# A change to a kernel

A Trainium2 kernel in Tile for eight cores. Each change is traced through the code before it is run; then its result is given, and at the end why.

## The inputs

From the reference program:

~~~python
kernel_name = 'mk_adaln_d1_jaxref_r2_dcf314'
~~~

The reference program's inputs, by name, type and shape, before any split over the cores:

~~~text
L0_attn_x: bfloat16 [2, 4096, 512]
L0_attn_x_r: bfloat16 [1, 1, 512]
L0_attn_x_w: bfloat16 [1, 1, 512]
L0_attn_x_k: bfloat16 [1, 1, 512]
L0_attn_x_v: bfloat16 [1, 1, 512]
L0_attn_x_a: bfloat16 [1, 1, 512]
L0_attn_x_g: bfloat16 [1, 1, 512]
L0_attn_W_r: bfloat16 [512, 512]
L0_attn_W_w: bfloat16 [512, 512]
L0_attn_W_k: bfloat16 [512, 512]
L0_attn_W_v: bfloat16 [512, 512]
L0_attn_W_a: bfloat16 [512, 512]
L0_attn_W_g: bfloat16 [512, 512]
L0_attn_W_out: bfloat16 [512, 512]
L0_attn_b_out: bfloat16 [512]
L0_attn_gn_w: bfloat16 [512]
L0_attn_gn_b: bfloat16 [512]
L0_ffn_W1: bfloat16 [512, 2048]
L0_ffn_b1: bfloat16 [2048]
L0_ffn_W2: bfloat16 [2048, 512]
L0_ffn_b2: bfloat16 [512]
L0_c: bfloat16 [2, 512]
L0_wmod: bfloat16 [512, 3072]
~~~

## The kernel

This version passes the check below. Parts that the changes do not touch are left out, as marked.

~~~python
import ml_dtypes
import numpy as np
import concourse.bass as bass
from concourse import mybir
from concourse.libnrt import ArmIdentity
from concourse.kernels.custom_comms.operand import get_peer_info
BF = mybir.dt.bfloat16
F32 = mybir.dt.float32
ALU = mybir.AluOpType
ACT = mybir.ActivationFunctionType
ENG = mybir.EngineType
GROUPS = [list(range(8))]
ALL = ("core_a", "core_b", "hbm")
LN_EPS = 1e-5
GN_EPS = 0.00064
ORDER = ["w", "k", "a", "v", "r", "g"]
def input_shard_spec():
    spec = {f"L0_attn_W_{j}": (("core_a", "core_b"), None) for j in ORDER}
    spec["L0_attn_W_out"] = (ALL, None)
    spec["L0_wmod"] = (None, ALL)
    return spec
def _tables():
# ... lines 23 to 38 left out
def kernel(tc, ins, outs):
# ... lines 40 to 44 left out
    V, S, G, T, SP = nc.vector, nc.scalar, nc.gpsimd, nc.tensor, nc.sync
# ... lines 46 to 50 left out
    with tc.sbuf_pool(name="per", bufs=1) as per, \
# ... lines 52 to 56 left out
        xt = per.tile([128, 8, 512], BF, name="xt")
        WTo = per.tile([128, 8, 4, 64], BF, name="WTo")
        W1 = per.tile([128, 4, 2048], BF, name="W1")
        W2 = per.tile([128, 16, 512], BF, name="W2")
        cst = per.tile([128, 512], BF, name="cst")
        ident, Cm, Bm, ones = (cst[:, i * 128:(i + 1) * 128] for i in range(4))
        tb = per.tile([128, 101], F32, name="tb")
        vec = per.tile([128, 48], F32, name="vec")
        modc = per.tile([128, 24], F32, name="modc")
        rows = per.tile([128, 2, 512], BF, name="rows")
        epsl = per.tile([128, 3], F32, name="epsl")
        for i, e in enumerate((LN_EPS, GN_EPS, 512 * LN_EPS)):
            V.memset(epsl[:, i:i + 1], e)
        dec = mid.tile([128, 4, 1024], F32, name="dec")
        Pp = mid.tile([128, 4, 1024], BF, name="Pp")
        ak = mid.tile([128, 4, 1024], BF, name="ak")
        rT = mid.tile([128, 4, 1024], BF, name="rT")
        gT = mid.tile([128, 4, 1024], BF, name="gT")
        pay = mid.tile([128, 8], F32, name="pay")
        ev = mid.tile([128, 8, 8], F32, name="ev")
        carry = mid.tile([128, 32], F32, name="carry")
        zero1 = mid.tile([128, 1], F32, name="zero1")
        V.memset(zero1[:], 0.0)
        zeros = zero1[:, 0:1].to_broadcast([128, 512])
        Cc = mid.tile([128, 4, 128], BF, name="Cc")
        Dp = mid.tile([128, 4, 8], F32, name="Dp")
        Ep = mid.tile([128, 4, 8], F32, name="Ep")
        with tc.sbuf_pool(name="early", bufs=1) as early, \
                tc.sbuf_pool(name="rot", bufs=2) as rot:
            WT = [early.tile([128, 8, 4, 128], BF, name=f"WT{j}") for j in range(3)] + [WTo]
            hT = early.tile([128, 4, 1032], BF, name="hT")
            xxT = early.tile([128, 4, 1024], BF, name="xxT")
            c8 = early.tile([8, 128], BF, name="c8")
            vr = early.tile([48, 128], BF, name="vr")
            wm = early.tile([128, 4, 384], BF, name="wm")
            xh = early.tile([1, 512], BF, name="xh")
            wsl = [early.tile([128, 512], BF, name=f"wsl{i}") for i in range(7)]
            def vrow(q, lo, hi, name):
                t = ins[name]
                src = t[:].rearrange("(c p) -> c p", p=128) if len(t.shape) == 1 else \
                    t[:, :, :].rearrange("a b (c p) -> (a b c) p", p=128)
                q.dma_start(out=vr[lo:hi, :], in_=src)
# ... lines 99 to 109 left out
            for n, j in enumerate(ORDER):
                vrow(SP if n % 2 else G, 4 * n, 4 * n + 4, f"L0_attn_x_{j}")
            vrow(G, 24, 28, "L0_attn_gn_w")
            vrow(G, 28, 32, "L0_attn_gn_b")
            vrow(SP, 32, 48, "L0_ffn_b1")
            cc_f = early.tile([128, 8], F32, name="cc_f")
            sg = early.tile([128, 8], F32, name="sg")
            scb = early.tile([128, 2, 4], BF, name="scb")
            mpay = early.tile([128, 6], F32, name="mpay")
            mrec = early.tile([128, 8, 6], F32, name="mrec")
            wpay = [early.tile([128, 4, 128 if j < 3 else 64], BF, name=f"wpay{j}") for j in range(4)]
            idm = early.tile([128, 2, 128], BF, name="idm")
            st = early.tile([128, 9, 6], F32, name="st")
            mv = early.tile([128, 9, 2], F32, name="mv")
            rstd = early.tile([128, 9], F32, name="rstd")
            xnh = early.tile([1, 512], BF, name="xnh")
            hh = early.tile([128, 4], F32, name="hh")
            sa, ca1, sb, cb1 = (modc[:, 4 * i:4 * i + 4] for i in (0, 1, 3, 4))
            mixc = lambda n, c: vec[:, 4 * n + c:4 * n + c + 1]
            def stats(t):
                V.bn_stats(st[:, t, :], xt[:, t, :])
            def aggr(ts):
                for t in ts:
                    V.bn_aggr(mv[:, t, :], st[:, t, :])
            def rstds(lo, hi):
                S.activation(rstd[:, lo:hi], mv[:, lo:hi, 1], ACT.Abs_reciprocal_sqrt, bias=epsl[:, 0:1])
            def normalized(t):
                xn = rot.tile([128, 512], BF, name="xn", bufs=4)
                V.tensor_scalar(out=xn[:], in0=xt[:, t, :], scalar1=mv[:, t, 0:1], scalar2=rstd[:, t:t + 1],
                                op0=ALU.subtract, op1=ALU.mult)
                return xn
            def turned(tps, t, xn):
                for c in range(4):
                    T.transpose(tps[c // 2][:, c % 2, t % 4 * 128:(t % 4 + 1) * 128], xn[:, c * 128:(c + 1) * 128], ident)
            def modulated(hf, tps):
                for c in range(4):
                    S.activation(hT[:, c, 8 + hf * 512:520 + hf * 512], tps[c // 2][:, c % 2, :], ACT.Identity,
                                 scale=ca1[:, c:c + 1], bias=sa[:, c:c + 1])
            def wblock(i):
                tp = pmm.tile([128, 4, 128], F32, name="mm")
                for ic in range(4):
                    for k in range(2):
                        T.matmul(tp[:, ic, :], lhsT=wsl[2 * i + k][:, ic * 128:(ic + 1) * 128], rhs=idm[:, k, :],
                                 start=(k == 0), stop=(k == 1))
                S.activation(wpay[i][:], tp[:], ACT.Copy)
            def lw(n, ic, oc):
                return WT[n // 2][:, 2 * oc + n % 2, ic, :]
            def scaled(n, hf, eng):
                mix = rot.tile([128, 4, 512], BF, name="mix", bufs=6)
                for c in range(4):
                    eng.tensor_scalar(out=mix[:, c, :], in0=xxT[:, c, half(hf)], scalar1=mixc(n, c), scalar2=0.0,
                                      op0=ALU.mult, op1=ALU.add)
                return mix
            def scaling(n, hf):
                mix = rot.tile([128, 4, 512], BF, name="mix", bufs=6)
                def piece(c):
                    S.activation(mix[:, c, :], xxT[:, c, half(hf)], ACT.Identity, scale=mixc(n, c))
                return mix, piece
            def summed(mix, hf, eng):
                hs = slice(8 + hf * 512, 520 + hf * 512)
                if eng is V:
                    V.tensor_tensor(out=mix[:], in0=mix[:], in1=hT[:, :, hs], op=ALU.add)
                else:
                    for c in range(4):
                        eng.tensor_tensor(out=mix[:, c, :], in0=mix[:, c, :], in1=hT[:, c, hs], op=ALU.add)
            def mixed0(hf):
                hs = slice(8 + hf * 512, 520 + hf * 512)
                mix = rot.tile([128, 4, 512], BF, name="mix", bufs=6)
                def diff(c):
                    V.tensor_tensor(out=xxT[:, c, half(hf)], in0=hT[:, c, 7 + hf * 512:519 + hf * 512], in1=hT[:, c, hs],
                                    op=ALU.subtract)
# ... lines 181 to 192 left out
            def product(n, mix, oc):
                ps = pmm.tile([128, 512], F32, name="mm")
                for ic in range(4):
                    T.matmul(ps[:], lhsT=lw(n, ic, oc), rhs=mix[:, ic, :], start=(ic == 0), stop=(ic == 3))
                return ps
            def products(n, mix, done, between=lambda oc: None):
                if n == 0:
                    pss = [pmm.tile([128, 512], F32, name="mm") for _ in range(4)]
                    for c in range(4):
                        for oc in range(4):
                            T.matmul(pss[oc][:], lhsT=lw(n, c, oc), rhs=mix[:, c, :], start=(c == 0), stop=(c == 3))
                    for oc in range(4):
                        done(oc, pss[oc])
                        between(oc)
                    return
                for oc in range(4):
                    done(oc, product(n, mix, oc))
                    between(oc)
            def half(hf):
                return slice(hf * 512, (hf + 1) * 512)
            def w_sig(hf):
                return lambda oc, ps: S.activation(dec[:, oc, half(hf)], ps[:], ACT.Sigmoid, scale=-1.0)
            def w_scan(hf, ocs=range(4)):
                for oc in ocs:
                    V.tensor_tensor_scan(out=Pp[:, oc, half(hf)], data0=dec[:, oc, half(hf)], data1=zeros,
                                         initial=1.0 if hf == 0 else Pp[:, oc, 511:512], op0=ALU.mult, op1=ALU.add)
            def k_tanh(hf):
                return lambda oc, ps: S.activation(ak[:, oc, half(hf)], ps[:], ACT.Tanh)
            al = [rT[:, :, half(hf)] for hf in range(2)]
            def a_sig(hf):
                return lambda oc, ps: S.activation(al[hf][:, oc, :], ps[:], ACT.Sigmoid)
            def a_mult(hf):
                V.tensor_tensor(out=ak[:, :, half(hf)], in0=ak[:, :, half(hf)], in1=al[hf], op=ALU.mult)
            def v_copy(hf):
                return lambda oc, ps: S.activation(al[hf][:, oc, :], ps[:], ACT.Copy)
            def v_scan(hf):
                for oc in range(4):
                    u = rot.tile([128, 512], BF, name="u")
                    V.tensor_tensor(out=u[:], in0=al[hf][:, oc, :], in1=ak[:, oc, half(hf)], op=ALU.mult)
                    V.tensor_tensor_scan(out=ak[:, oc, half(hf)], data0=dec[:, oc, half(hf)], data1=u[:],
                                         initial=0.0 if hf == 0 else ak[:, oc, 511:512], op0=ALU.mult, op1=ALU.add)
            def g_sig(hf):
                return lambda oc, ps: S.activation(gT[:, oc, half(hf)], ps[:], ACT.Sigmoid)
            def r_sig(hf):
                return lambda oc, ps: S.activation(rT[:, oc, half(hf)], ps[:], ACT.Sigmoid)
            def r_mult(hf, ocs):
                q = slice(ocs[0], ocs[-1] + 1)
                V.tensor_tensor(out=ak[:, q, half(hf)], in0=ak[:, q, half(hf)], in1=rT[:, q, half(hf)], op=ALU.mult)
                V.tensor_tensor(out=Pp[:, q, half(hf)], in0=Pp[:, q, half(hf)], in1=rT[:, q, half(hf)], op=ALU.mult)
            sgn = early.tile([128, 2, 4], F32, name="sgn")
            mag = early.tile([128, 2, 4], F32, name="mag")
            dg = gT[:, 0, :].rearrange("p (q n) -> p q n", q=8)
            gab = early.tile([128, 512], BF, name="gab")
            bo = early.tile([128, 512], BF, name="bo")
            b2 = early.tile([128, 512], BF, name="b2")
            gbb2 = per.tile([128, 512], F32, name="gbb2")
            def gate_columns():
                for k, i in ((0, 2), (1, 5)):
                    V.tensor_scalar(out=sgn[:, k, :], in0=modc[:, 4 * i:4 * i + 4], scalar1=0.0, scalar2=2.0,
                                    op0=ALU.is_ge, op1=ALU.mult)
                    V.scalar_tensor_tensor(out=mag[:, k, :], in0=modc[:, 4 * i:4 * i + 4], scalar=-1.0,
                                           in1=modc[:, 4 * i:4 * i + 4], op0=ALU.mult, op1=ALU.max)
                V.tensor_scalar(out=modc[:, 16:20], in0=modc[:, 16:20], scalar1=512 ** 0.5, scalar2=None, op0=ALU.mult)
                V.tensor_scalar(out=mag[:], in0=mag[:], scalar1=0.25, scalar2=None, op0=ALU.max)
                V.scalar_tensor_tensor(out=mag[:].rearrange("p k c -> p (k c)"), in0=sgn[:].rearrange("p k c -> p (k c)"),
                                       scalar=-1.0, in1=mag[:].rearrange("p k c -> p (k c)"), op0=ALU.add, op1=ALU.mult)
            def gate_diagonals():
                for q in range(8):
                    G.tensor_scalar(out=dg[:, q, :], in0=ident, scalar1=mag[:, q // 4, q % 4:q % 4 + 1], scalar2=0.0,
                                    op0=ALU.mult, op1=ALU.add)
            def gate_rows():
                for k in range(2):
                    pr = pgn.tile([128, 512], F32, name="cen")
                    T.matmul(pr[:], lhsT=ones, rhs=dg[:, 4 * k:4 * k + 4, :].rearrange("p c n -> p (c n)"), start=True, stop=True)
                    S.activation(rows[:, k, :], pr[:], ACT.Copy)
            def gated_bias():
                G.tensor_tensor(out=gab[:], in0=rows[:, 0, :], in1=bo[:], op=ALU.mult)
            def gated_x(ts):
                for t in ts:
                    G.tensor_tensor(out=xt[:, t, :], in0=xt[:, t, :], in1=gab[:], op=ALU.add)
            def bank(pool):
                return pool.tile([128, 512], F32, name="cen" if pool is pgn else "tp" if pool is ptp else "mm")
            def gn_front(hf, c, pool):
                sl = half(hf)
                cen = bank(pool)
                T.matmul(cen[:], lhsT=Cm, rhs=ak[:, c, sl], start=True, stop=False)
                T.matmul(cen[:], lhsT=Cc[:, c, :], rhs=Pp[:, c, sl], start=False, stop=True)
                sq = gnp.tile([128, 512], BF, name="sq", bufs=3)
                S.activation(sq[:], cen[:], ACT.Square)
                wcen = gnp.tile([128, 512], BF, name="wcen", bufs=4)
                V.tensor_scalar(out=wcen[:], in0=cen[:], scalar1=vec[:, 24 + c:25 + c], scalar2=None, op0=ALU.mult)
                return wcen, sq
            def gn_var(f, pool):
                var = bank(pool)
                T.matmul(var[:], lhsT=Bm, rhs=f[1][:], start=True, stop=True)
                return var
            def gn_rstd(var):
                rs = gnp.tile([128, 512], BF, name="rs", bufs=3)
                S.activation(rs[:], var[:], ACT.Abs_reciprocal_sqrt, bias=epsl[:, 1:2])
                return rs
            def gn_gate(hf, c, f, rs):
                wcen = f[0]
                V.tensor_tensor(out=wcen[:], in0=wcen[:], in1=rs[:], op=ALU.mult)
                V.scalar_tensor_tensor(out=gT[:, c, half(hf)], in0=wcen[:], scalar=vec[:, 28 + c:29 + c],
                                       in1=gT[:, c, half(hf)], op0=ALU.add, op1=ALU.mult)
            x1s = [dec[:, 2 * hf:2 * hf + 2, :].rearrange("p a (b f) -> p (a b) f", f=512) for hf in range(2)]
            h2s = [rT[:, :, half(hf)] for hf in range(2)]
            sms = [per.tile([128, 4], F32, name=f"sm{hf}") for hf in range(2)]
            vss = [per.tile([128, 4], F32, name=f"vs{hf}") for hf in range(2)]
            def out_mm(t, pool):
                ps = bank(pool)
                for ic in range(4):
                    T.matmul(ps[:], lhsT=gT[:, ic, t * 128:(t + 1) * 128], rhs=WTo[:, :, ic, :],
                             start=(ic == 0), stop=(ic == 3))
                return ps
            def out_x1(t, ps):
                hf, tq = t // 4, t % 4
                x1, sm, vs = x1s[hf], sms[hf], vss[hf]
                V.scalar_tensor_tensor(out=x1[:, tq, :], in0=ps[:], scalar=1.0, in1=xt[:, t, :], op0=ALU.mult, op1=ALU.add,
                                       accum_out=sm[:, tq:tq + 1])
                V.tensor_scalar(out=sm[:, tq:tq + 1], in0=sm[:, tq:tq + 1], scalar1=-1.0 / 512, scalar2=None, op0=ALU.mult)
                junk = gnp.tile([128, 512], BF, name="sq", bufs=3)
                S.activation(junk[:], x1[:, tq, :], ACT.Square, bias=sm[:, tq:tq + 1], accum_out=vs[:, tq:tq + 1])
                S.activation(vs[:, tq:tq + 1], vs[:, tq:tq + 1], ACT.Abs_reciprocal_sqrt, bias=epsl[:, 2:3])
            def out_xn(t):
                hf, tq = t // 4, t % 4
                xn = gnp.tile([128, 512], BF, name="tt", bufs=4)
                V.tensor_scalar(out=xn[:], in0=x1s[hf][:, tq, :], scalar1=sms[hf][:, tq:tq + 1], scalar2=vss[hf][:, tq:tq + 1],
                                op0=ALU.add, op1=ALU.mult)
                return xn
            def out_turn(tps, t, xn):
                for c in range(4):
                    T.transpose(tps[c // 2][:, c % 2, (t % 4) * 128:(t % 4 + 1) * 128], xn[:, c * 128:(c + 1) * 128], ident)
            def out_h2(hf, tps):
                for c in range(4):
                    if c % 2 == 0:
                        S.activation(h2s[hf][:, c, :], tps[c // 2][:, c % 2, :], ACT.Identity,
                                     scale=cb1[:, c:c + 1], bias=sb[:, c:c + 1])
                    else:
                        V.tensor_scalar(out=h2s[hf][:, c, :], in0=tps[c // 2][:, c % 2, :], scalar1=cb1[:, c:c + 1],
                                        scalar2=sb[:, c:c + 1], op0=ALU.mult, op1=ALU.add)
            with tc.collective(replica_groups=GROUPS, shared_outs=[mrec[:], ev[:]] + [w[:] for w in WT], sems=6) as cc:
                def send_w(j):
                    inc = cc.remote_dma_broadcast_einops(
                        WT[j][:].rearrange("p r i f -> p r (i f)"), wpay[j][:].rearrange("p i f -> p (i f)"),
                        remote_sem=cc.sems[1 + j], repeat="R p f -> S p R f")
                    cc.wait_inc(cc.sems[1 + j], inc, acquire=[WT[j][:]])
                with tc.manual_schedule(engines={ENG.PE, ENG.DVE, ENG.Activation, ENG.Pool}):
                    V.memset(mv[:], 1.0)
                    pc = pgn.tile([128, 8], BF, name="cen")
                    T.transpose(pc[:], c8[:], ident[0:8, 0:8])
                    V.tensor_copy(cc_f[:], pc[:])
                    S.activation(sg[:], cc_f[:], ACT.Sigmoid)
                    S.activation(rstd[:, 8:9], epsl[:, 0:1], ACT.Abs_reciprocal_sqrt)
                    stats(0)
                    V.tensor_tensor(out=scb[:].rearrange("p b c -> p (b c)"), in0=sg[:], in1=cc_f[:], op=ALU.mult)
# ... lines 349 to 354 left out
                    pm = pgn.tile([128, 6], F32, name="cen")
# ... lines 356 to 375 left out
                    SP.dma_start(out=bo[:], in_=ins["L0_attn_b_out"][:].partition_broadcast(128))
                    SP.dma_start(out=b2[:], in_=ins["L0_ffn_b2"][:].partition_broadcast(128))
                    x1 = normalized(1)
                    S.activation(gab[0:1, :], xh[:], ACT.Copy, scale=-1.0 / 512, accum_out=mv[0:1, 8, 0:1])
                    S.activation(gab[0:1, :], xh[:], ACT.Square, bias=mv[0:1, 8, 0:1], accum_out=mv[0:1, 8, 1:2])
                    S.activation(rstd[0:1, 8:9], mv[0:1, 8, 1:2], ACT.Abs_reciprocal_sqrt, scale=1.0 / 512, bias=epsl[0:1, 0:1])
                    stats(2)
                    stats(3)
                    aggr(range(2, 4))
                    rstds(2, 4)
                    pv = pgn.tile([128, 48], BF, name="cen")
                    T.transpose(pv[:], vr[:], ident[0:48, 0:48])
                    V.tensor_scalar(out=xnh[:], in0=xh[:], scalar1=mv[0:1, 8, 0:1], scalar2=rstd[0:1, 8:9],
                                    op0=ALU.add, op1=ALU.mult)
                    x2 = normalized(2)
                    x3 = normalized(3)
                    mr = mrec[:].rearrange("p r (j b) -> p (r j) b", b=2)
                    V.tensor_scalar(out=modc[:], in0=mr[:, :, 0], scalar1=tb[:, 97:98], scalar2=None, op0=ALU.mult)
                    V.scalar_tensor_tensor(out=modc[:], in0=mr[:, :, 1], scalar=tb[:, 98:99], in1=modc[:],
                                           op0=ALU.mult, op1=ALU.add)
                    for i in (1, 4):
                        V.tensor_scalar(out=modc[:, 4 * i:4 * i + 4], in0=modc[:, 4 * i:4 * i + 4], scalar1=1.0,
                                        scalar2=None, op0=ALU.add)
                    V.tensor_copy(vec[:], pv[:])
                    ta = [ptp.tile([128, 2, 512], BF, name="tp") for _ in range(2)]
                    turned(ta, 0, x0)
                    turned(ta, 1, x1)
                    ph = pgn.tile([128, 4, 2], BF, name="cen")
                    for c in range(4):
                        T.transpose(ph[:, c, 0:1], xnh[:, c * 128:(c + 1) * 128], ident[0:1, 0:1])
                    turned(ta, 2, x2)
                    turned(ta, 3, x3)
                    modulated(0, ta)
                    V.tensor_tensor(out=hh[:], in0=ph[:, :, 0], in1=ca1, op=ALU.mult)
                    V.tensor_tensor(out=hh[:], in0=hh[:], in1=sa, op=ALU.add)
                    V.tensor_scalar(out=hT[:, :, 7], in0=hh[:], scalar1=tb[:, 0:1], scalar2=None, op0=ALU.mult)
                    wa = mixed0(0)
                    ka = scaled(1, 0, G)
                    wblock(1)
                    send_w(1)
                    a0 = scaled(2, 0, G)
                    summed(ka, 0, V)
                    products(0, wa, w_sig(0))
                    for t in (4, 5, 6, 7):
                        stats(t)
# ... lines 421 to 427 left out
                    tb1 = [ptp.tile([128, 2, 512], BF, name="tp") for _ in range(2)]
# ... lines 429 to 436 left out
                    tp = pgn.tile([128, 4, 64], BF, name="cen")
# ... lines 438 to 445 left out
                    SP.dma_start(out=W1[:], in_=ins["L0_ffn_W1"][:, :].rearrange("(ic p) n -> p ic n", p=128))
                    SP.dma_start(out=W2[:], in_=ins["L0_ffn_W2"][:, :].rearrange("(kc p) n -> p kc n", p=128))
                    kb = scaled(1, 1, V)
                    summed(kb, 1, V)
                    a1 = scaled(2, 1, G)
                    send_w(3)
                    summed(v0, 0, G)
                    r0, piece = scaling(4, 0)
                    products(1, kb, k_tanh(1), piece)
                    w_scan(0, range(2, 4))
                    summed(a1, 1, V)
                    gate_rows()
                    summed(r0, 0, G)
                    w_scan(1)
                    v1, piece = scaling(3, 1)
                    products(2, a1, a_sig(1), piece)
                    a_mult(0)
                    summed(v1, 1, G)
                    g0, piece = scaling(5, 0)
                    products(3, v0, v_copy(0), piece)
                    a_mult(1)
                    summed(g0, 0, G)
                    gated_bias()
                    r1, piece = scaling(4, 1)
                    products(3, v1, v_copy(1), piece)
                    v_scan(0)
                    summed(r1, 1, G)
                    g1, piece = scaling(5, 1)
                    products(4, r0, r_sig(0), piece)
                    v_scan(1)
                    V.tensor_copy(pay[:, 0:4], ak[:, :, 1023])
                    V.tensor_copy(pay[:, 4:8], Pp[:, :, 1023])
                    inc = cc.remote_dma_broadcast_einops(ev[:], pay[:], remote_sem=cc.sems[5], repeat="R p f -> S p R f")
                    cc.wait_inc(cc.sems[5], inc, acquire=[ev[:]])
                    summed(g1, 1, G)
                    for ic in range(4):
                        G.tensor_tensor(out=WTo[:, :, ic, :], in0=WTo[:, :, ic, :],
                                        in1=rows[:, 0, :].rearrange("p (r f) -> p r f", r=8), op=ALU.mult)
                    gated_x(range(8))
                    r_mult(0, range(0, 2))
                    evr = ev[:].rearrange("p r f -> p f r")
                    m3 = lambda o: tb[:, o:o + 32].rearrange("p (c r) -> p c r", c=4)
                    V.tensor_tensor(out=Dp[:], in0=evr[:, 4:8, :], in1=m3(1), op=ALU.mult)
                    V.tensor_tensor(out=Ep[:], in0=evr[:, 0:4, :], in1=m3(65), op=ALU.mult)
                    V.tensor_tensor(out=Dp[:], in0=Dp[:], in1=m3(33), op=ALU.add)
                    V.tensor_tensor_scan(out=carry[:], data0=Dp[:].rearrange("p c r -> p (c r)"),
                                         data1=Ep[:].rearrange("p c r -> p (c r)"), initial=0.0, op0=ALU.mult, op1=ALU.add)
                    for c in range(4):
                        V.tensor_scalar(out=Cc[:, c, :], in0=Cm, scalar1=carry[:, c * 8 + 7:c * 8 + 8], scalar2=None, op0=ALU.mult)
                    r_mult(0, range(2, 4))
                    fa = []
                    def fronts(oc):
                        if oc >= 2:
                            for c in (2 * oc - 4, 2 * oc - 3):
                                fa.append(gn_front(0, c, pgn if oc == 2 else ptp))
                    products(5, g0, g_sig(0), fronts)
                    va = [gn_var(fa[c], pgn) for c in range(2)]
                    pr = [product(4, r1, 0)]
                    va += [gn_var(fa[c], ptp) for c in range(2, 4)]
                    sa_ = [gn_rstd(v) for v in va]
                    pr += [product(4, r1, oc) for oc in range(1, 4)]
                    for oc in range(4):
                        r_sig(1)(oc, pr[oc])
                    for c in range(4):
                        gn_gate(0, c, fa[c], sa_[c])
                    products(5, g1, g_sig(1))
                    r_mult(1, range(0, 2))
                    r_mult(1, range(2, 4))
                    o = [out_mm(t, pmm) for t in range(4)]
                    fb, xa = [], []
                    out_x1(0, o[0])
                    out_x1(1, o[1])
                    out_x1(2, o[2])
                    xa.append(out_xn(0))
                    out_x1(3, o[3])
                    fb.append(gn_front(1, 0, pgn))
                    fb.append(gn_front(1, 1, pgn))
                    xa.append(out_xn(1))
                    xa.append(out_xn(2))
                    tps = [ptp.tile([128, 2, 512], BF, name="tp") for _ in range(2)]
                    out_turn(tps, 0, xa[0])
                    out_turn(tps, 1, xa[1])
                    xa.append(out_xn(3))
                    fb.append(gn_front(1, 2, pmm))
                    out_turn(tps, 2, xa[2])
                    fb.append(gn_front(1, 3, pmm))
                    vb = [gn_var(fb[c], pgn) for c in range(2)]
                    out_turn(tps, 3, xa[3])
                    out_h2(0, tps)
                    sb_ = [gn_rstd(v) for v in vb]
                    G.tensor_tensor(out=gbb2[:], in0=rows[:, 1, :], in1=b2[:], op=ALU.mult)
                    for kc in range(16):
                        G.tensor_tensor(out=W2[:, kc, :], in0=W2[:, kc, :], in1=rows[:, 1, :], op=ALU.mult)
        with tc.sbuf_pool(name="late", bufs=1, reuse_waits="tile") as late:
            land = [late.tile([128, 7, 512 if t < 7 else 256], BF, name=f"land{t}") for t in range(9)]
            def hidden(hf, hook=None):
                h1 = []
                for kc in range(16):
                    ps = pmm.tile([128, 512], F32, name="mm")
                    for ic in range(4):
                        T.matmul(ps[:], lhsT=W1[:, ic, kc * 128:(kc + 1) * 128], rhs=h2s[hf][:, ic, :],
                                 start=(ic == 0), stop=(ic == 3))
                    h = late.tile([128, 512], BF, name="h1", bufs=18)
                    if kc % 2 == 0:
                        S.activation(h[:], ps[:], ACT.Relu, bias=vec[:, 32 + kc:33 + kc])
                    else:
                        V.tensor_scalar(out=h[:], in0=ps[:], scalar1=vec[:, 32 + kc:33 + kc], scalar2=0.0,
                                        op0=ALU.add, op1=ALU.max)
                    h1.append(h)
                    if hook is not None:
                        hook(kc)
                for tq in range(4):
                    G.tensor_tensor(out=x1s[hf][:, tq, :], in0=x1s[hf][:, tq, :], in1=gbb2[:], op=ALU.add)
                return h1
            def contract(hf, h1, cc):
                x1 = x1s[hf]
                for tq in range(4):
                    t = hf * 4 + tq
                    for n0, n1, sem in ((0, 512, t),) if t < 7 else ((0, 256, 7), (256, 512, 8)):
                        ps = pmm.tile([128, 512], F32, name="mm")
                        for kc in range(16):
                            T.matmul(ps[:, 0:n1 - n0], lhsT=h1[kc][:, tq * 128:(tq + 1) * 128], rhs=W2[:, kc, n0:n1],
                                     start=(kc == 0), stop=(kc == 15))
                        y = gnp.tile([128, n1 - n0], BF, name=f"y{n1 - n0}")
                        V.tensor_tensor(out=y[:], in0=ps[:, 0:n1 - n0], in1=x1[:, tq, n0:n1], op=ALU.add)
                        for arm in tc.SwitchCoreId([ENG.Pool, ENG.SP], n=128):
                            r = arm.logical % 8
                            if r == 0:
                                SP.dma_start(out=outr[t][:, 0, n0:n1], in_=y[:])
                                if t == 0:
                                    cc.wait_entry_barrier(synchronizes=[l[:] for l in land])
                                cc.wait_inc(cc.sems[sem], 80, acquire=[land[sem][:]])
                                SP.dma_start(out=outr[t][:, 1:8, n0:n1], in_=land[sem][:])
                            else:
                                peer = get_peer_info(arm.pa, place[arm.logical - r])
                                cc.remote_dma(land[sem][:, r - 1, :], y[:], remote_sem=cc.sems[sem], pid=peer.peer_pid,
                                              routing_id=peer.peer_routing_id, dma_engine_mask=peer.peer_dma_mask)
            ob, nb = {}, []
            def second_half(kc):
                if kc == 1:
                    vb.extend(gn_var(fb[c], pgn) for c in range(2, 4))
                    sb_.extend(gn_rstd(v) for v in vb[2:])
                elif 2 <= kc < 6:
                    gn_gate(1, kc - 2, fb[kc - 2], sb_[kc - 2])
                if 6 <= kc < 10:
                    ob[kc - 2] = out_mm(kc - 2, pgn)
                if 7 <= kc < 11:
                    out_x1(kc - 3, ob[kc - 3])
                if kc == 12:
                    nb.extend(out_xn(t) for t in range(4, 8))
                if kc == 14:
                    tps = [ptp.tile([128, 2, 512], BF, name="tp") for _ in range(2)]
                    for t in range(4):
                        out_turn(tps, t, nb[t])
                    out_h2(1, tps)
            with tc.manual_schedule(engines={ENG.PE, ENG.Activation, ENG.DVE}):
                ha = hidden(0, second_half)
            with tc.collective(replica_groups=GROUPS, shared_outs=[l[:] for l in land], sems=9) as cc:
                contract(0, ha, cc)
                hb = hidden(1)
                contract(1, hb, cc)
~~~

## The check

Each version is built for the chip and then run in the instruction-level simulator with its race detector on. The run must end, and the outputs must be finite and agree with the reference within bounds. A version can fail by a data race, a semaphore race, a deadlock, NaN or inf, wrong values, a read of memory that it has not written, or a refusal by the build. The simulator fills memory that was never written with NaN and refuses most reads of bytes that still belong to an earlier tile. Tile gives a tile its slot at its first write; tiles of one tag take their slots in the order in which the code first writes them, while other ready work may be reordered; a deadlock over slots is found when the kernel is built.

## Change 1, to the kernel above

~~~diff
--- before.py
+++ after.py
@@ -226,10 +226,16 @@
             def v_copy(hf):
                 return lambda oc, ps: S.activation(al[hf][:, oc, :], ps[:], ACT.Copy)
             def v_scan(hf):
-                for oc in range(4):
+                us = []
+                def product_of(oc):
                     u = rot.tile([128, 512], BF, name="u")
                     V.tensor_tensor(out=u[:], in0=al[hf][:, oc, :], in1=ak[:, oc, half(hf)], op=ALU.mult)
-                    V.tensor_tensor_scan(out=ak[:, oc, half(hf)], data0=dec[:, oc, half(hf)], data1=u[:],
+                    us.append(u)
+                product_of(0)
+                for oc in range(4):
+                    if oc < 3:
+                        product_of(oc + 1)
+                    V.tensor_tensor_scan(out=ak[:, oc, half(hf)], data0=dec[:, oc, half(hf)], data1=us[oc][:],
                                          initial=0.0 if hf == 0 else ak[:, oc, 511:512], op0=ALU.mult, op1=ALU.add)
             def g_sig(hf):
                 return lambda oc, ps: S.activation(gT[:, oc, half(hf)], ps[:], ACT.Sigmoid)
@@ -280,8 +286,10 @@
                 sq = gnp.tile([128, 512], BF, name="sq", bufs=3)
                 S.activation(sq[:], cen[:], ACT.Square)
                 wcen = gnp.tile([128, 512], BF, name="wcen", bufs=4)
+                return wcen, sq, cen, c
+            def gn_weigh(f):
+                wcen, _, cen, c = f
                 V.tensor_scalar(out=wcen[:], in0=cen[:], scalar1=vec[:, 24 + c:25 + c], scalar2=None, op0=ALU.mult)
-                return wcen, sq
             def gn_var(f, pool):
                 var = bank(pool)
                 T.matmul(var[:], lhsT=Bm, rhs=f[1][:], start=True, stop=True)
@@ -323,13 +331,13 @@
             def out_turn(tps, t, xn):
                 for c in range(4):
                     T.transpose(tps[c // 2][:, c % 2, (t % 4) * 128:(t % 4 + 1) * 128], xn[:, c * 128:(c + 1) * 128], ident)
-            def out_h2(hf, tps):
+            def out_h2(hf, tps, cols=slice(0, 512)):
                 for c in range(4):
                     if c % 2 == 0:
-                        S.activation(h2s[hf][:, c, :], tps[c // 2][:, c % 2, :], ACT.Identity,
+                        S.activation(h2s[hf][:, c, cols], tps[c // 2][:, c % 2, cols], ACT.Identity,
                                      scale=cb1[:, c:c + 1], bias=sb[:, c:c + 1])
                     else:
-                        V.tensor_scalar(out=h2s[hf][:, c, :], in0=tps[c // 2][:, c % 2, :], scalar1=cb1[:, c:c + 1],
+                        V.tensor_scalar(out=h2s[hf][:, c, cols], in0=tps[c // 2][:, c % 2, cols], scalar1=cb1[:, c:c + 1],
                                         scalar2=sb[:, c:c + 1], op0=ALU.mult, op1=ALU.add)
             with tc.collective(replica_groups=GROUPS, shared_outs=[mrec[:], ev[:]] + [w[:] for w in WT], sems=6) as cc:
                 def send_w(j):
@@ -457,12 +465,12 @@
                     gate_rows()
                     summed(r0, 0, G)
                     w_scan(1)
-                    v1, piece = scaling(3, 1)
-                    products(2, a1, a_sig(1), piece)
+                    v1 = scaled(3, 1, V)
+                    products(2, a1, a_sig(1))
                     a_mult(0)
                     summed(v1, 1, G)
-                    g0, piece = scaling(5, 0)
-                    products(3, v0, v_copy(0), piece)
+                    g0 = scaled(5, 0, V)
+                    products(3, v0, v_copy(0))
                     a_mult(1)
                     summed(g0, 0, G)
                     gated_bias()
@@ -482,6 +490,9 @@
                         G.tensor_tensor(out=WTo[:, :, ic, :], in0=WTo[:, :, ic, :],
                                         in1=rows[:, 0, :].rearrange("p (r f) -> p r f", r=8), op=ALU.mult)
                     gated_x(range(8))
+                    G.tensor_tensor(out=gbb2[:], in0=rows[:, 1, :], in1=b2[:], op=ALU.mult)
+                    for kc in range(16):
+                        G.tensor_tensor(out=W2[:, kc, :], in0=W2[:, kc, :], in1=rows[:, 1, :], op=ALU.mult)
                     r_mult(0, range(0, 2))
                     evr = ev[:].rearrange("p r f -> p f r")
                     m3 = lambda o: tb[:, o:o + 32].rearrange("p (c r) -> p c r", c=4)
@@ -493,69 +504,51 @@
                     for c in range(4):
                         V.tensor_scalar(out=Cc[:, c, :], in0=Cm, scalar1=carry[:, c * 8 + 7:c * 8 + 8], scalar2=None, op0=ALU.mult)
                     r_mult(0, range(2, 4))
-                    fa = []
-                    def fronts(oc):
-                        if oc >= 2:
-                            for c in (2 * oc - 4, 2 * oc - 3):
-                                fa.append(gn_front(0, c, pgn if oc == 2 else ptp))
-                    products(5, g0, g_sig(0), fronts)
+                    products(5, g0, g_sig(0))
+                    fa = [gn_front(0, c, pgn) for c in range(2)]
+                    for f in fa:
+                        gn_weigh(f)
+                    pr = [product(4, r1, 0)]
+                    r_sig(1)(0, pr[0])
+                    fa += [gn_front(0, c, ptp) for c in range(2, 4)]
+                    for f in fa[2:]:
+                        gn_weigh(f)
                     va = [gn_var(fa[c], pgn) for c in range(2)]
-                    pr = [product(4, r1, 0)]
+                    pr.append(product(4, r1, 1))
                     va += [gn_var(fa[c], ptp) for c in range(2, 4)]
-                    sa_ = [gn_rstd(v) for v in va]
-                    pr += [product(4, r1, oc) for oc in range(1, 4)]
-                    for oc in range(4):
+                    ra = [gn_rstd(v) for v in va]
+                    pr += [product(4, r1, oc) for oc in range(2, 4)]
+                    for oc in range(1, 4):
                         r_sig(1)(oc, pr[oc])
                     for c in range(4):
-                        gn_gate(0, c, fa[c], sa_[c])
+                        gn_gate(0, c, fa[c], ra[c])
                     products(5, g1, g_sig(1))
                     r_mult(1, range(0, 2))
                     r_mult(1, range(2, 4))
-                    o = [out_mm(t, pmm) for t in range(4)]
-                    fb, xa = [], []
-                    out_x1(0, o[0])
-                    out_x1(1, o[1])
-                    out_x1(2, o[2])
-                    xa.append(out_xn(0))
-                    out_x1(3, o[3])
-                    fb.append(gn_front(1, 0, pgn))
-                    fb.append(gn_front(1, 1, pgn))
-                    xa.append(out_xn(1))
-                    xa.append(out_xn(2))
-                    tps = [ptp.tile([128, 2, 512], BF, name="tp") for _ in range(2)]
-                    out_turn(tps, 0, xa[0])
-                    out_turn(tps, 1, xa[1])
-                    xa.append(out_xn(3))
-                    fb.append(gn_front(1, 2, pmm))
-                    out_turn(tps, 2, xa[2])
-                    fb.append(gn_front(1, 3, pmm))
-                    vb = [gn_var(fb[c], pgn) for c in range(2)]
-                    out_turn(tps, 3, xa[3])
-                    out_h2(0, tps)
-                    sb_ = [gn_rstd(v) for v in vb]
-                    G.tensor_tensor(out=gbb2[:], in0=rows[:, 1, :], in1=b2[:], op=ALU.mult)
-                    for kc in range(16):
-                        G.tensor_tensor(out=W2[:, kc, :], in0=W2[:, kc, :], in1=rows[:, 1, :], op=ALU.mult)
         with tc.sbuf_pool(name="late", bufs=1, reuse_waits="tile") as late:
             land = [late.tile([128, 7, 512 if t < 7 else 256], BF, name=f"land{t}") for t in range(9)]
-            def hidden(hf, hook=None):
+            def neurons(hf, kc, ps, cols=slice(0, 512)):
+                for ic in range(4):
+                    T.matmul(ps[:, cols], lhsT=W1[:, ic, kc * 128:(kc + 1) * 128], rhs=h2s[hf][:, ic, cols],
+                             start=(ic == 0), stop=(ic == 3))
+            def rectified(kc, ps, on_act):
+                h = late.tile([128, 512], BF, name="h1", bufs=18)
+                if on_act:
+                    S.activation(h[:], ps[:], ACT.Relu, bias=vec[:, 32 + kc:33 + kc])
+                else:
+                    V.tensor_scalar(out=h[:], in0=ps[:], scalar1=vec[:, 32 + kc:33 + kc], scalar2=0.0,
+                                    op0=ALU.add, op1=ALU.max)
+                return h
+            def biased(hf):
+                for tq in range(4):
+                    G.tensor_tensor(out=x1s[hf][:, tq, :], in0=x1s[hf][:, tq, :], in1=gbb2[:], op=ALU.add)
+            def hidden(hf):
                 h1 = []
                 for kc in range(16):
-                    ps = pmm.tile([128, 512], F32, name="mm")
-                    for ic in range(4):
-                        T.matmul(ps[:], lhsT=W1[:, ic, kc * 128:(kc + 1) * 128], rhs=h2s[hf][:, ic, :],
-                                 start=(ic == 0), stop=(ic == 3))
-                    h = late.tile([128, 512], BF, name="h1", bufs=18)
-                    if kc % 2 == 0:
-                        S.activation(h[:], ps[:], ACT.Relu, bias=vec[:, 32 + kc:33 + kc])
-                    else:
-                        V.tensor_scalar(out=h[:], in0=ps[:], scalar1=vec[:, 32 + kc:33 + kc], scalar2=0.0,
-                                        op0=ALU.add, op1=ALU.max)
-                    h1.append(h)
-                    if hook is not None:
-                        hook(kc)
-                for tq in range(4):
-                    G.tensor_tensor(out=x1s[hf][:, tq, :], in0=x1s[hf][:, tq, :], in1=gbb2[:], op=ALU.add)
+                    ps = bank(pmm)
+                    neurons(hf, kc, ps)
+                    h1.append(rectified(kc, ps, kc % 2 == 0))
+                biased(hf)
                 return h1
             def contract(hf, h1, cc):
                 x1 = x1s[hf]
@@ -580,26 +573,62 @@
                                 peer = get_peer_info(arm.pa, place[arm.logical - r])
                                 cc.remote_dma(land[sem][:, r - 1, :], y[:], remote_sem=cc.sems[sem], pid=peer.peer_pid,
                                               routing_id=peer.peer_routing_id, dma_engine_mask=peer.peer_dma_mask)
-            ob, nb = {}, []
-            def second_half(kc):
-                if kc == 1:
-                    vb.extend(gn_var(fb[c], pgn) for c in range(2, 4))
-                    sb_.extend(gn_rstd(v) for v in vb[2:])
-                elif 2 <= kc < 6:
-                    gn_gate(1, kc - 2, fb[kc - 2], sb_[kc - 2])
-                if 6 <= kc < 10:
-                    ob[kc - 2] = out_mm(kc - 2, pgn)
-                if 7 <= kc < 11:
-                    out_x1(kc - 3, ob[kc - 3])
-                if kc == 12:
-                    nb.extend(out_xn(t) for t in range(4, 8))
-                if kc == 14:
-                    tps = [ptp.tile([128, 2, 512], BF, name="tp") for _ in range(2)]
-                    for t in range(4):
-                        out_turn(tps, t, nb[t])
-                    out_h2(1, tps)
             with tc.manual_schedule(engines={ENG.PE, ENG.Activation, ENG.DVE}):
-                ha = hidden(0, second_half)
+                lo, hi = slice(0, 256), slice(256, 512)
+                o = [out_mm(t, pmm) for t in range(4)]
+                out_x1(0, o[0])
+                out_x1(1, o[1])
+                xn0 = out_xn(0)
+                out_x1(2, o[2])
+                xn1 = out_xn(1)
+                out_x1(3, o[3])
+                fb = [gn_front(1, c, pgn) for c in range(2)]
+                xn2 = out_xn(2)
+                tps = [ptp.tile([128, 2, 512], BF, name="tp") for _ in range(2)]
+                out_turn(tps, 0, xn0)
+                out_turn(tps, 1, xn1)
+                out_h2(0, tps, lo)
+                xn3 = out_xn(3)
+                fb += [gn_front(1, c, pmm) for c in range(2, 4)]
+                pk = [bank(pmm) for _ in range(2)]
+                for kc in range(2):
+                    neurons(0, kc, pk[kc], lo)
+                out_turn(tps, 2, xn2)
+                out_turn(tps, 3, xn3)
+                for f in fb[2:]:
+                    gn_weigh(f)
+                out_h2(0, tps, hi)
+                for f in fb[:2]:
+                    gn_weigh(f)
+                pk += [bank(pmm) for _ in range(2)]
+                for kc in range(2, 4):
+                    neurons(0, kc, pk[kc], lo)
+                vb = [gn_var(fb[c], pgn) for c in range(2)]
+                rb = [gn_rstd(v) for v in vb]
+                ha = []
+                for kc in range(4):
+                    neurons(0, kc, pk[kc], hi)
+                    ha.append(rectified(kc, pk[kc], True))
+                vb += [gn_var(fb[c], pgn) for c in range(2, 4)]
+                rb += [gn_rstd(v) for v in vb[2:]]
+                ob, nb = {}, []
+                for kc in range(4, 16):
+                    ps = bank(pmm)
+                    neurons(0, kc, ps)
+                    ha.append(rectified(kc, ps, kc < 9 or kc % 2 == 0))
+                    if kc < 8:
+                        gn_gate(1, kc - 4, fb[kc - 4], rb[kc - 4])
+                    if 9 <= kc < 13:
+                        ob[kc - 5] = out_mm(kc - 5, pgn)
+                    if 10 <= kc < 14:
+                        out_x1(kc - 6, ob[kc - 6])
+                    if kc >= 14:
+                        nb.extend(out_xn(t) for t in range(2 * kc - 24, 2 * kc - 22))
+                tps = [ptp.tile([128, 2, 512], BF, name="tp") for _ in range(2)]
+                for t in range(4):
+                    out_turn(tps, t, nb[t])
+                out_h2(1, tps)
+            biased(0)
             with tc.collective(replica_groups=GROUPS, shared_outs=[l[:] for l in land], sems=9) as cc:
                 contract(0, ha, cc)
                 hb = hidden(1)
~~~

### Trace

1. The hunks, in order.
   - `v_scan`: each `u` product is issued one trip ahead of its scan. Tag `u`, in `rot` with bufs=2.
   - `gn_front` / `gn_weigh`: the VectorE read of `cen` becomes a separate call. Tags `wcen` (4) and `sq` (3).
   - `out_h2`: gains `cols`.
   - `v1`, `g0`: scaled on VectorE, where ScalarE pieces stood. Tag `mix` (6).
   - `gbb2` and the `W2` gating move earlier on GpSimd.
   - The first-half group norm is reordered over `pgn`, `pmm` and `ptp`.
   - `hidden` splits into `neurons`, `rectified` and `biased`.
   - The out-projection, second-half fronts and first hidden layer are rewritten in the manual block under `late`.

2. Does `v_scan` run out of `u` slots? VectorE order: u0, u1, scan0, u2, scan1, u3, scan2, scan3. u2 needs u0's slot, whose last reader scan0 precedes it. u3 needs u1's, read by scan1 just before. Product `oc+1` reads `ak[:, oc+1]` while scan `oc` writes `ak[:, oc]`, so no value changes. Closed.

3. `v1 = scaled(3, 1, V)` and `g0 = scaled(5, 0, V)` read `xxT` and `vec`, complete by then, and write bf16 SBUF; the operands are legal for VectorE. Live `mix` tiles when `g0` is first written are v0, r0, v1 and g0, with a1 read by the `products(2, a1, ...)` just above. That is at most 5 of 6. The earlier allocations are partly left out, but the printed live set fits.

4. The moved GpSimd work reads `rows[:, 1, :]` (written by `gate_rows`), `b2` and `W2` (loaded by DMA), all issued earlier, and stays inside the life of `early`. All operands are in SBUF. The rewritten late block reads gT, WTo, xt, dec, rT, modc, vec and cst, none of them allocated in `early`. Closed.

5. What are the PSUM pool sizes, given that the pool lines are left out? Every tile here occupies one bank. `products(0, ...)` keeps four `mm` tiles accumulating with `c` outermost, so `pmm` needs at least 4. `ta` holds two `tp` tiles at once, so `ptp` needs at least 2. The Trainium skill's PSUM page gives 8 banks, which leaves at most 2 for `pgn`. The splits are 4/2/2, or 5 or more `mm` banks with only one `cen` bank (or three `tp`).

6. First-half group norm. PE: cen0, cen1 (`pgn`), product 0, cen2, cen3 (`ptp`), var0, var1, product 1, var2, var3. ScalarE: sq0, sq1, r_sig 0, sq2, sq3. Only three `sq` slots exist, so sq3 waits for var0's read of sq0. Can PE reach var0? It needs cen0's bank, freed by sq0 and weigh0, both earlier. Nothing PE issues between cen3 and var0 needs sq3. So var0 runs, sq3 follows, then the four rs tiles (bufs=3): rs3 waits for `gn_gate(0, 0)` on VectorE, which needs only rs0. No cycle here.

7. Split `neurons`: lo writes columns 0:256 of `pk[kc]` and finishes with stop; hi then starts in the same bank with `start=(ic == 0)`. Does the second start destroy lo? The Trainium skill's PSUM page states that the first matmul's flag clears bits over the bank and leaves the data. Lo adds nothing afterwards, so its values stand. `rectified` reads after both. Closed.

8. Transposes for tokens 2 and 3 write the `tps` banks while `out_h2(0, tps, lo)` reads them. Tile orders same-bank pairs of different engines within one tensor. Only speed is affected.

9. Late block, slots of `sq`. ScalarE in code order: the four `junk` tiles of `out_x1` (each dies at once), Square of `fb[0]`, Square of `fb[1]`, `out_h2` lo, Square of `fb[2]`, Square of `fb[3]`. The Squares write sq0, sq1, sq2 and sq3. Readers are `gn_var(fb[c], pgn)`, and the first appears after `neurons(0, kc, pk[kc], lo)` for kc 2 and 3. With `bufs=3`, sq0, sq1 and sq2 hold all slots, and sq3 waits for var0 on PE.

10. PE in code order over the same stretch: o0..o3, cen0, cen1 (`pgn`), turns 0 and 1, cen2, cen3 (`pmm`), lo of pk0, lo of pk1, turns 2 and 3, lo of pk2, lo of pk3, then var0. With four `mm` banks: o0..o3 are released by `out_x1`; cen2, cen3, pk0 and pk1 take all four. pk0 and pk1 are not read until `rectified`, after their hi matmuls, which follow var0. So pk2 takes cen2's bank (sq2 and weigh2 done). pk3 needs cen3's bank.

11. Who frees cen3? Its readers are `S.activation(sq[:], cen[:], ACT.Square)` for c=3, and `gn_weigh(fb[3])`. VectorE's weigh3 can run. The Square is the blocked sq3. The ring is: `neurons(0, 3, pk[3], lo)` on PE waits for cen3's bank; cen3 waits for sq3 on ScalarE; sq3 waits for an `sq` slot; that slot waits for var0 on PE, behind the matmul for pk3. Can PE pass it? `tc.manual_schedule(engines={ENG.PE, ENG.Activation, ENG.DVE})` keeps PE and ScalarE in the written order. The ring does not open.

12. Does the other bank split escape? With one `pgn` bank, cen1 on PE waits for cen0's release by `gn_weigh(fb[0])`. On VectorE that stands after `out_h2(0, tps, lo)` and `hi`, which need turns PE issues after cen1. That is a ring too. With two `pgn` and two `ptp` banks, `pmm` is 4 and step 11 holds.

13. Why did the older order not close this ring? There, var0 followed cen3 and `out_turn(tps, 2, ...)` with no new `mm` tile between; the hidden layer's banks came after. Four fronts against three `sq` slots were then only a stall.

14. Remaining places: `rb` has 4 tags over 3 slots and waits only on gates; `biased(0)` precedes `contract`; `h1` holds 16 of 18. Nothing fails earlier.

15. Ranking: the slot cycle of steps 9 to 11 depends on no timing. It joins `sq` slots and `mm` banks across PE and ScalarE, and should be found when the kernel is built. Forecast: deadlock.

Verdict before the run: it deadlocks (chance of passing: 4 in 100).

### Result

The version deadlocked.

~~~text
concourse.bass_interp.DeadlockException: Deadlock detected!
Tile sq_1049 (needed by I-1050, InstActivation from kernel.py::287) is waiting for a slot of tag 'sq' (without tag= or offset=, a tile's tag is its name) of pool 'gnp' (bufs=3); all of that tag's slots are held by sq_1013, sq_1019, sq_1043.
Tile mm_1079 (needed by I-1084, InstMatmult from kernel.py::532) is waiting for a slot of tag 'mm' (without tag= or offset=, a tile's tag is its name) of pool 'pmm' (bufs=4); all of that tag's slots are held by mm_1046, mm_1052, mm_1053, mm_1078.
If the tiles on a line above must be live at the same time, raise bufs= for their tag or give some of them another tag.
Core 0, ins I-1071, InstTensorScalarPtr from kernel.py::292 deadlocked waiting for instruction I-1050, InstActivation from kernel.py::287 to complete in instruction I-1071
Core 0, ins I-1072, InstActivation from kernel.py::337 deadlocked waiting for instruction I-1050, InstActivation from kernel.py::287 to start in instruction I-1072
Core 0, ins I-1073, InstTensorScalarPtr from kernel.py::340 deadlocked waiting for instruction I-1072, InstActivation from kernel.py::337 to complete in instruction I-1073
Core 0, ins I-1073, InstTensorScalarPtr from kernel.py::340 deadlocked waiting for instruction I-1071, InstTensorScalarPtr from kernel.py::292 to start in instruction I-1073
Core 0, ins I-1074, InstActivation from kernel.py::337 deadlocked waiting for instruction I-1072, InstActivation from kernel.py::337 to start in instruction I-1074
Core 0, ins I-1075, InstTensorScalarPtr from kernel.py::340 deadlocked waiting for instruction I-1074, InstActivation from kernel.py::337 to complete in instruction I-1075
Core 0, ins I-1075, InstTensorScalarPtr from kernel.py::340 deadlocked waiting for instruction I-1073, InstTensorScalarPtr from kernel.py::340 to start in instruction I-1075
[cut]
~~~

## Trying a fix

Steps 9 to 11 find the ring: `sq_1049` is the fourth front's Square, `mm_1079` is `pk[3]`. Beyond them, I-1071, the fourth weigh, waits for I-1050. So `gn_var(fb[0], pgn)` must precede `pk[3]`, and the weigh freeing its bank must precede I-1071. The listing is cut.

~~~diff
--- before.py
+++ after.py
@@ -596,13 +596,11 @@
                 out_turn(tps, 2, xn2)
                 out_turn(tps, 3, xn3)
-                for f in fb[2:]:
+                for f in fb:
                     gn_weigh(f)
                 out_h2(0, tps, hi)
-                for f in fb[:2]:
-                    gn_weigh(f)
+                vb = [gn_var(fb[c], pgn) for c in range(2)]
                 pk += [bank(pmm) for _ in range(2)]
                 for kc in range(2, 4):
                     neurons(0, kc, pk[kc], lo)
-                vb = [gn_var(fb[c], pgn) for c in range(2)]
                 rb = [gn_rstd(v) for v in vb]
                 ha = []
~~~

VectorE frees both `cen` banks before its third weigh, so var0 runs ahead of `pk[2]` and `pk[3]`, releases a `sq` slot, and the fourth Square and weigh free the last `mm` bank. No tile or byte is added. The later `rs` wait needs only `gn_gate(1, 0)`, and the later `pgn` banks are freed by `rb` and `out_x1`. The remaining risk is a race or value fault in the late block that the deadlock hid. Chance of passing: 85 in 100.

The patched version passed the check.

The run confirms that this order ends and passes; the patched version was not run on a chip. The patch cures the ring. It gives up two of the change's placements: the weighs of `fb[0]` and `fb[1]` after `out_h2(0, tps, hi)`, and two `gn_var` calls after `pk[2]` and `pk[3]`. "must precede `pk[3]`" and "must precede I-1071" are too strong: a fourth `sq` slot would also open the ring with both orders kept, if SBUF has room.

## Why change 1 failed

The deciding rule is that a tile of a full tag waits for the last use of a tile holding a slot, while `tc.manual_schedule` lets no engine that it lists pass its waiting instruction. The ring comes from the slot counts and the written engine order.

In the first passing kernel no new `mm` tile stood between the last front and `vb`. Each weigh also sat inside `gn_front`, so those of `fb[0]` and `fb[1]` freed the `pgn` banks before the last front. Three `sq` slots then only made engines wait.

On a chip. The build stops while the instructions are being ordered, so no program exists and nothing reaches a chip.

The trace in hindsight. The forecast was right. Steps 9 to 11 decided it.

Step 11, "VectorE's weigh3 can run", is false: the message has that weigh waiting for the fourth Square to complete. This matters for a repair, because moving `vb` up alone would leave the weighs of `fb[0]` and `fb[1]` behind it, and var0 needs the bank that the first of them frees. The patched version moves both.

Step 5, "5 or more `mm` banks", is false by its own minimums: 8 - 2 - 1 leaves at most 5.

Step 14, "4 tags over 3 slots", is false: four tiles share the one tag `rs`, with three slots.

Step 5 rested on left-out pool lines; the message settles `pmm` at 4, which makes the alternative with 5 `mm` banks idle. It also has PE stopped at `pk[3]`, past cen1, so by step 12 `pgn` has more than one bank.

The pass of the patched version shows that the deadlock hid no second fault that the check finds.

To carry over. When work is reordered in a fixed engine order, list for each tag the tiles live at once and find the instruction that frees the first slot; check that neither it nor an earlier instruction on its engine waits, directly or through others, for the instruction that lacks the slot, be it for a slot, a bank or its completion. Then do the same for each instruction that frees a bank, on its own engine.
